# A change to a kernel

A Trainium2 kernel in raw Bass. Each change is traced through the code before it is run; then its result is given, and at the end why.

## The inputs

The reference program's inputs, by name, type and shape:

~~~text
L0_attn_hidden_states: float32 [8, 512, 256]
L0_attn_Wq: float32 [256, 256]
L0_attn_Wk: float32 [256, 256]
L0_attn_Wv: float32 [256, 256]
L0_attn_Wb: float32 [4, 256]
L0_attn_conv_q: float32 [256, 4]
L0_attn_conv_k: float32 [256, 4]
L0_attn_conv_v: float32 [256, 4]
L0_attn_fir_s: float32 [4, 64, 3]
L0_attn_fir_m: float32 [4, 64, 15]
L0_attn_fir_l: float32 [4, 64, 63]
L0_attn_gate_w: float32 [4, 5, 256]
L0_attn_gate_b: float32 [4, 5]
L0_attn_log_temp: float32 [4, 1]
L0_attn_eps_param: float32 [4, 1]
L0_attn_norm_w: float32 [64]
L0_attn_Wo: float32 [256, 256]
L0_ffn_weight: float32 [256, 256]
L0_ffn_aux_weight1: float32 [256, 256]
L0_ffn_aux_weight2: float32 [256, 256]
L0_ffn_bias: float32 [256]
L1_attn_Wq: float32 [256, 1024]
L1_attn_bq: float32 [1024]
L1_attn_Wkv: float32 [256, 256]
L1_attn_bkv: float32 [256]
L1_attn_Wo: float32 [1024, 256]
L1_ffn_Wr: float32 [48, 256]
L1_ffn_W1: float32 [48, 4, 256, 256]
L1_ffn_b1: float32 [48, 4, 256]
L1_ffn_W2: float32 [48, 4, 256, 64]
L1_ffn_b2: float32 [48, 4, 64]
L2_attn_Wq: float32 [256, 256]
L2_attn_Wk: float32 [256, 256]
L2_attn_Wv: float32 [256, 256]
L2_attn_Wo: float32 [256, 256]
L2_attn_q_scale: float32 [16]
L2_attn_k_scale: float32 [16]
L2_ffn_w_gate: int32 [768, 256]
L2_ffn_w_up: int32 [768, 256]
L2_ffn_w_down: int32 [256, 768]
L3_attn_W_in: float32 [1024, 256]
L3_attn_W_conv: float32 [512, 1, 4]
L3_attn_b_conv: float32 [512]
L3_attn_W_xproj: float32 [48, 512]
L3_attn_W_dt: float32 [512, 16]
L3_attn_b_dt: float32 [512]
L3_attn_A_log: float32 [512, 16]
L3_attn_D: float32 [512]
L3_attn_W_out: float32 [256, 512]
L3_ffn_w_router: float32 [256, 8]
L3_ffn_w1: float32 [8, 256, 512]
L3_ffn_w3: float32 [8, 256, 512]
L3_ffn_w2: float32 [8, 512, 256]
L3_ffn_ws1: float32 [256, 512]
L3_ffn_ws3: float32 [256, 512]
L3_ffn_ws2: float32 [512, 256]
~~~

## The kernel

This version passes the check below. Parts that the changes do not touch are left out, as marked.

~~~python
from contextlib import ExitStack
import math
import numpy as np
import concourse.bass as bass
from concourse import mybir
P = 128
NB = 8
L = 512
D = 256
NT = L // P
KD = D // P
EPS = 1e-5
# ... lines 13 to 17 left out
I32 = mybir.dt.int32
U32 = mybir.dt.uint32
BF16 = mybir.dt.bfloat16
STAGES = (0, 1, 2, 3, 4, 5, 6, 7)
class Scope:
# ... lines 23 to 29 left out
    def sb(self, name, shape, dt=F32):
        return self.ctx.enter_context(self.nc.sbuf_tensor(f"{self.stage}_{name}", shape, dt))
    def ps(self, name, shape, dt=F32):
        return self.ctx.enter_context(self.nc.psum_tensor(f"{self.stage}_{name}", shape, dt))
    def sem(self, name):
        s = self.ctx.enter_context(self.nc.semaphore(f"{self.stage}_{name}"))
        self.sems.append(s)
        return s
    def clear(self):
        for s in self.sems:
            self.nc.sync.sem_clear(s)
        self.nc.all_engine_barrier(sem_only=True)
class Chain:
    def __init__(self, eng, sem):
        self.eng, self.sem, self.n = eng, sem, 0
    def link(self, ins):
        self.n += 1
        ins.then_inc(self.sem, 1)
        self.eng.wait_ge(self.sem, self.n)
# ... lines 49 to 52 left out
        self.xn = sc.sb("xn", [P, NT, D])
        self.xnT = sc.sb("xnT", [P, KD, L])
        self.stat = sc.sb("stat", [P, NT, 6])
        self.mv = sc.sb("mv", [P, NT, 2])
        self.rstd = sc.sb("rstd", [P, NT])
        self.ystat = sc.sb("ystat", [P, NT, 6])
        self.ymv = sc.sb("ymv", [P, NT, 2])
        self.yrstd = sc.sb("yrstd", [P, NT])
        self.ynm = sc.sb("ynm", [P, NT])
        self.yn = sc.sb("yn", [P, NT, D])
        self.x_in = sc.sem("x_in")
        self.xr_in = sc.sem("xr_in")
        self.var_ready = sc.sem("var_ready")
        self.rstd_ready = sc.sem("rstd_ready")
        self.xn_ready = sc.sem("xn_ready")
        self.xnT_ready = sc.sem("xnT_ready")
        self.y_var_ready = sc.sem("y_var_ready")
        self.y_scale_ready = sc.sem("y_scale_ready")
        self.yn_ready = sc.sem("yn_ready")
# ... lines 72 to 76 left out
def norm_in_vector(nc, dve, n, link):
    dve.wait_ge(n.x_in, 16)
    for t in range(NT):
        last = nc.vector.bn_stats(n.stat[:, t, :], n.x[:, t, :])
    link(last)
    for t in range(NT):
        last = nc.vector.bn_aggr(n.mv[:, t, :], n.stat[:, t, :])
# ... lines 84 to 88 left out
def norm_in_pool(nc, pool, n, eps):
    pool.wait_ge(n.var_ready, 1)
    nc.gpsimd.tensor_scalar(n.rstd[:, :], n.mv[:, :, 1], EPS, None, ALU.add).then_inc(n.rstd_ready, 1)
    pool.wait_ge(n.rstd_ready, 1)
    nc.gpsimd.tensor_tensor(n.rstd[:, :], n.rstd[:, :], eps.minus_half[:, 0:NT], ALU.pow).then_inc(n.rstd_ready, 1)
def norm_in_tensor(nc, pe, n, xT_ps, ident):
    for t in range(NT):
        pe.wait_ge(n.xn_ready, t + 1)
        for k in range(KD):
            last = nc.tensor.transpose(xT_ps[k][:, t * P:(t + 1) * P], n.xn[:, t, k * P:(k + 1) * P], ident[:, :])
    last.then_inc(n.xT_ps_ready, 1)
def norm_in_evacuate(nc, act, n, xT_ps):
    act.wait_ge(n.xT_ps_ready, 1)
    for k in range(KD):
        nc.scalar.activation(n.xnT[:, k, :], xT_ps[k][:, :], ACT.Copy).then_inc(n.xnT_ready, 1)
def norm_out_vector(nc, dve, n, link, y):
    for t in range(NT):
        last = nc.vector.bn_stats(n.ystat[:, t, :], y(t))
    link(last)
    for t in range(NT):
        last = nc.vector.bn_aggr(n.ymv[:, t, :], n.ystat[:, t, :])
    last.then_inc(n.y_var_ready, 1)
def norm_out_scalar(nc, act, n, y):
    act.wait_ge(n.y_scale_ready, 3)
    for t in range(NT):
        nc.scalar.activation(n.yn[:, t, :], y(t), ACT.Identity, bias=n.ynm[:, t:t + 1],
                             scale=n.yrstd[:, t:t + 1]).then_inc(n.yn_ready, 1)
def norm_out_pool(nc, pool, n, eps):
    pool.wait_ge(n.y_var_ready, 1)
    nc.gpsimd.tensor_scalar(n.yrstd[:, :], n.ymv[:, :, 1], EPS, None, ALU.add)
    nc.gpsimd.tensor_scalar(n.ynm[:, :], n.ymv[:, :, 0], -1.0, None, ALU.mult).then_inc(n.y_scale_ready, 1)
# ... lines 120 to 123 left out
    nc.gpsimd.tensor_tensor(n.ynm[:, :], n.ynm[:, :], n.yrstd[:, :], ALU.mult).then_inc(n.y_scale_ready, 1)
    pool.wait_ge(n.xr_in, 16)
    for t in range(NT):
        pool.wait_ge(n.yn_ready, t + 1)
        nc.gpsimd.tensor_tensor(n.yn[:, t, :], n.yn[:, t, :], n.xr[:, t, :], ALU.add).then_inc(n.x_out, 1)
def norm_out_store(sp, n, dst, b):
    sp.wait_ge(n.x_out, NT)
    sp.dma_start(rows(dst)[b], n.yn[:, :, :]).then_inc(n.x_stored, 16)
    sp.wait_ge(n.x_stored, 16)
def load_rows(sp, n, src, b):
    sp.dma_start(n.xr[:, :, :], rows(src)[(b + NB - 1) & (NB - 1)]).then_inc(n.xr_in, 16)
    sp.dma_start(n.x[:, :, :], rows(src)[(b + 1) & (NB - 1)]).then_inc(n.x_in, 16)
def last_norm(nc, sc, n, src, dst, c, y, dch):
    with nc.Block() as block:
        @block.sync
        def _(sp):
            sp.dma_start(n.xr[:, :, :], rows(src)[NB - 1]).then_inc(n.xr_in, 16)
            norm_out_store(sp, n, dst, NB - 1)
        @block.vector
        def _(dve):
            norm_out_vector(nc, dve, n, Chain(dve, dch).link, y)
        @block.scalar
        def _(act):
            norm_out_scalar(nc, act, n, y)
        @block.gpsimd
        def _(pool):
            norm_out_pool(nc, pool, n, c)
    sc.clear()
def first_norm(nc, sc, n, src, c, xT_ps, dch, y):
    with nc.Block() as block:
        @block.sync
        def _(sp):
            sp.dma_start(n.x[:, :, :], rows(src)[0]).then_inc(n.x_in, 16)
        @block.vector
        def _(dve):
            link = Chain(dve, dch).link
            for t in range(NT):
                last = nc.vector.memset(y(t), 0.0)
            link(last)
            norm_in_vector(nc, dve, n, link)
        @block.gpsimd
        def _(pool):
            norm_in_pool(nc, pool, n, c)
        @block.tensor
        def _(pe):
            norm_in_tensor(nc, pe, n, xT_ps, c.ident)
        @block.scalar
        def _(act):
            norm_in_evacuate(nc, act, n, xT_ps)
    sc.clear()
class Consts:
    pass
def constants(nc, ctx):
    c = Consts()
    c.ident = ctx.enter_context(nc.sbuf_tensor("ident", [P, P], F32))
    c.minus_half = ctx.enter_context(nc.sbuf_tensor("minus_half", [P, 64], F32))
# ... lines 180 to 186 left out
    with nc.Block() as block:
        @block.gpsimd
        def _(pool):
            nc.gpsimd.memset(c.ident[:, :], 0.0)
# ... lines 191 to 195 left out
            nc.gpsimd.memset(c.minus_half[:, :], -0.5).then_inc(const_done, 1)
            pool.wait_ge(const_done, 1)
            for ident in (c.ident, c.ident16):
                nc.gpsimd.affine_select(out=ident[:, :], in_=ident[:, :], compare_op=ALU.not_equal, fill=1.0,
# ... lines 200 to 203 left out
                                    base=0, pattern=[[1, P]], channel_multiplier=-1).then_inc(const_done, 1)
            pool.wait_ge(const_done, 5)
    return c
def norm_in_vector_stats(nc, dve, n, link):
    dve.wait_ge(n.x_in, 16)
    for t in range(NT):
        last = nc.vector.bn_stats(n.stat[:, t, :], n.x[:, t, :])
    link(last)
    for t in range(NT):
        last = nc.vector.bn_aggr(n.mv[:, t, :], n.stat[:, t, :])
    last.then_inc(n.var_ready, 1)
def norm_in_vector_scale(nc, dve, n):
    dve.wait_ge(n.rstd_ready, 2)
    for t in range(NT):
        nc.vector.tensor_scalar(n.xn[:, t, :], n.x[:, t, :], n.mv[:, t, 0:1], n.rstd[:, t:t + 1],
                                ALU.subtract, ALU.mult).then_inc(n.xn_ready, 1)
def scores_in(nc, act, b, z, lg, pL, first, second):
    act.wait_ge(z["lg_ps"], b + 1)
    part, at = (first, b) if b < NB // 2 else (second, b - NB // 2)
    nc.scalar.activation(lg[part, at * L:(at + 1) * L], pL[b % 2][part, :], ACT.Copy).then_inc(z["lg_ready"], 1)
def add_rows(nc, pool, b, ring, z, out, res):
    pool.wait_ge(z["sum_ready"], b + 1)
# ... lines 226 to 391 stand in the diff
    JH = H // P
    NE = E + 1
    T = NB * L
    TT = T // P
    TILES = T * TOP // P + E - 1
    W_ROW = D + 1
    RING = 4
    XRING = 8
    DEEP = 4
    BLANK = (TILES + 2) // 3
    slots_d = nc.dram_tensor("top2_slots", [TILES * P, W_ROW], F32, kind="Internal").ap()
    done_d = nc.dram_tensor("top2_done", [TOP * T + TILES * P, D], F32, kind="Internal").ap()
    with Scope(nc, "top2") as sc:
        w1 = sc.sb("w1", [P, NE * KD, H])
        w3 = sc.sb("w3", [P, NE * KD, H])
        w2 = sc.sb("w2", [P, NE * JH, D])
        wr = sc.sb("wr", [P, KD, E])
        xall = sc.sb("xall", [P, TT, W_ROW])
        xT_sh = sc.sb("xT_sh", [P, NB, KD * L])
        x_in = sc.sb("x_in", [P, 2, NT, D])
        flat_in = x_in[:, :, :, :].rearrange("p a t d -> p a (t d)")
        g, hT = (flat_in[:, i, :].rearrange("p (a l) -> p a l", a=2) for i in range(2))
        stat = sc.sb("stat", [P, 2, NT, 6])
        mv = sc.sb("mv", [P, 2, NT, 2])
        rstd = sc.sb("rstd", [P, 2, NT])
# ... lines 417 to 437 left out
        of_tile_i = sc.sb("of_tile_i", [P, TILES], I32)
        slot = [sc.sb(f"slot{i}", [P, TT], U32) for i in range(TOP)]
        token = sc.sb("token", [P, TT], U32)
        bank = [sc.ps(f"bank{k}", [P, L]) for k in range(8)]
        sems = ("w_in", "var_ready", "rstd_ready", "xn_ready", "xT_ps", "xT_ready", "r_ps", "max_ready",
                "exp_ready", "picked_ready", "rank_ps", "slot_ready", "id_ready", "tile_ready", "spare_in", "sent",
                "gu_ps", "g_ready", "h_ready", "y_ps", "sh_ready", "xg_ps", "xgT_ready", "t_gu_ps",
                "t_g_ready", "t_h_ready", "hT_ps", "hT_ready", "t_y_ps", "t_y_ready",
                "sum_ready", "y_var", "y_scale", "yn_ready", "x_out", "dch", "pch", "consts", "blank")
# ... lines 447 to 453 left out
        rows_of = lambda a: a.rearrange("(b p t) d -> b p t d", t=NT, p=P)
        rows_in = lambda a: a.rearrange("b (p t) d -> b p t d", t=NT)
        blanks = [(i * BLANK, min((i + 1) * BLANK, TILES), t.rearrange("p a d -> p (a d)")[:, 0:BLANK * W_ROW]
                   .rearrange("p (i d) -> p i d", d=W_ROW)) for i, t in enumerate((w1, w3, w2))]
# ... lines 458 to 472 left out
        with nc.Block() as block:
            @block.sync
            def _(sp):
                sp.dma_start(wr[:, :, :], w["L3_ffn_w_router"].rearrange("(k p) e -> p k e", p=P)).then_inc(wr_in, 16)
                for b in range(NB):
                    if b >= 2:
                        sp.wait_ge(z["xn_ready"], b - 1)
                    sp.dma_start(x_in[:, b % 2, :, :], rows_in(src)[b]).then_inc(x_ready[b % 2], 16)
# ... lines 481 to 515 left out
            def _(dve):
                link = Chain(dve, z["dch"]).link
                def stats(b):
# ... lines 519 to 525 left out
                def scale(b):
                    dve.wait_ge(z["rstd_ready"], 2 * (b + 1))
                    for t in range(NT):
                        last = nc.vector.tensor_scalar(xall[:, b * NT + t, 0:D], x_in[:, b % 2, t, :], mv[:, b % 2, t, 0:1],
                                                       rstd[:, b % 2, t:t + 1], ALU.subtract, ALU.mult)
                    last.then_inc(z["xn_ready"], 1)
# ... lines 532 to 598 left out
                def product(j):
                    dve.wait_ge(z["t_g_ready"], j + 1)
                    if j >= 2:
                        dve.wait_ge(z["hT_ps"], j - 1)
                    nc.vector.tensor_tensor(g[:, j % 2, :], g[:, j % 2, :], bank[2 + j % 2][:, :], ALU.mult)\
                        .then_inc(z["t_h_ready"], 1)
                def turned(j):
                    dve.wait_ge(z["hT_ps"], j + 1)
                    if j >= 2:
                        dve.wait_ge(z["t_y_ps"], j - 1)
                    nc.vector.tensor_copy(hT[:, j % 2, :], bank[4][:, :]).then_inc(z["hT_ready"], 1)
# ... lines 610 to 638 left out
            def _(act):
# ... lines 640 to 665 left out
                def out(j):
                    act.wait_ge(z["t_y_ps"], j + 1)
                    if j >= RING:
                        act.wait_ge(y_sent[j % RING], 16 * (j // RING))
                    nc.scalar.activation(y[:, j % RING, :], bank[6 + j % 2][:, 0:D], ACT.Copy).then_inc(z["t_y_ready"], 1)
# ... lines 671 to 683 left out
                for b in range(NB):
                    act.wait_ge(z["y_scale"], 3 * (b + 1))
                    for t in range(NT):
                        last = nc.scalar.activation(shared(b)[:, t, :], shared(b)[:, t, :], ACT.Identity,
                                                    bias=nm[:, b % 2, t:t + 1], scale=rstd[:, b % 2, t:t + 1])
                    last.then_inc(z["yn_ready"], 1)
            @block.tensor
            def _(pe):
# ... lines 692 to 764 left out
                def up(j):
# ... lines 766 to 775 left out
                def down(j):
# ... lines 777 to 796 left out
            def _(pool):
                def add_rows(b):
                    pool.wait_ge(z["yn_ready"], b + 1)
                    nc.gpsimd.tensor_tensor(xres[:, b, :, :], xres[:, b, :, :], shared(b), ALU.add).then_inc(z["x_out"], 1)
# ... lines 801 to 868 left out
def stage_mqa(nc, w, src, dst, c):
    DH = w["L1_attn_Wkv"].shape[1] // 2
    H = w["L1_attn_Wq"].shape[1] // DH
    SCALE = float(np.float32(1.0 / np.sqrt(DH)))
    units = [(h, q) for h in range(H) for q in range(NT)]
    with Scope(nc, "mqa") as sc:
# ... lines 875 to 894 left out
        pY = sc.ps("pY", [P, NT, D])
        w_in = sc.sem("w_in")
# ... lines 897 to 912 left out
        with nc.Fori(0, NB) as b:
            with nc.Block() as block:
                @block.sync
                def _(sp):
                    load_rows(sp, n, src, b)
                    norm_out_store(sp, n, dst, (b + NB - 1) & (NB - 1))
                @block.vector
                def _(dve):
                    link = Chain(dve, dch).link
                    norm_out_vector(nc, dve, n, link, lambda t: pY[:, t, :])
                    for i in range(H + 1):
                        dve.wait_ge(proj_ps, i + 1)
                        out, bias = (kT[:, :], bk[:, 0:1]) if i == 0 else (qT[:, i - 1, :], bq[:, i - 1:i])
# ... lines 926 to 941 left out
                    def evacuate(u):
# ... lines 943 to 958 left out
                def _(act):
# ... lines 960 to 963 left out
                    for u, (h, q) in enumerate(units):
# ... lines 965 to 967 left out
                        nc.scalar.activation(prob[:, u % 3, 0:(q + 1) * P], pS[u % 2][:, 0:(q + 1) * P], ACT.Exp,
                                             bias=nmax[:, u:u + 1], accum_out=rsum[:, u:u + 1]).then_inc(exp_ready, 1)
# ... lines 970 to 1039 left out
def stage_silu_mha(nc, w, src, dst, c):
    H = w["L2_attn_q_scale"].shape[0]
    DH = D // H
# ... lines 1043 to 1046 left out
    NG = H // G
    KS = 6 * DH
    QT = 2 * D // P
    MAX_RING, RING, BUF, LEAD = 2, 3, 8, 16
    max_units = [(0, 0, 4), (1, 0, 2), (1, 2, 2)] + [(q, h, 1) for q in (2, 3) for h in range(G)]
    weight_units = [(k, h, 1) for k in (0, 1) for h in range(G)] + [(2, 0, 2), (2, 2, 2), (3, 0, 4)]
    NU = len(weight_units)
# ... lines 1054 to 1057 left out
    HOLD = 2
# ... lines 1059 to 1098 left out
        wt = {s: sc.sb("w" + s, [P, KD, D]) for s in "qkv"}
# ... lines 1100 to 1103 left out
        xn = sc.sb("xn", [P, NT, D])
        xnT = sc.sb("xnT", [P, KD, L])
        stat = sc.sb("stat", [P, NT, 6])
        mv = sc.sb("mv", [P, NT, 2])
        rstd = sc.sb("rstd", [P, NT])
        ystat = sc.sb("ystat", [P, NT, 6])
        ymv = sc.sb("ymv", [P, NT, 2])
        yrstd = sc.sb("yrstd", [P, NT])
        ynm = sc.sb("ynm", [P, NT])
        yn = sc.sb("yn", [P, NT, D])
# ... lines 1114 to 1134 left out
        pX = [sc.ps(f"pX{k}", [P, L]) for k in range(2)]
# ... lines 1136 to 1147 left out
        x_in = [sc.sem(f"x_in{i}") for i in range(2)]
# ... lines 1149 to 1156 left out
        def turned(j):
            return pM[j % MAX_RING][KS:, 0:L // 2].bitcast(BF16)
# ... lines 1159 to 1167 left out
                def load_x(b):
                    if b >= 2:
                        sp.wait_ge(xn_done, 2 * (b - 1))
                    sp.dma_start(x[:, b % 2, :, :], rows(src)[b]).then_inc(x_in[b % 2], 16)
# ... lines 1172 to 1389 left out
                def evacuate(out, kind, b, i, fn=ACT.Copy):
                    act.wait_ge(x_ps, uses[kind, b, i] + 1)
                    return nc.scalar.activation(out, bank(kind, b, i)[:, :], fn)
# ... lines 1393 to 1444 left out
                def raw_y(b, i):
                    if b:
                        act.wait_ge(y_st, 16 * b)
                    evacuate(yn[:, 2 * i:2 * i + 2, :].rearrange("p t d -> p (t d)"), "y", b, i).then_inc(yn_ready, 1)
                def y_norm(b, i):
                    act.wait_ge(y_scale, 3 * (b + 1))
                    for t in (2 * i, 2 * i + 1):
                        last = nc.scalar.activation(yn[:, t, :], yn[:, t, :], ACT.Identity, bias=ynm[:, t:t + 1],
                                                    scale=yrstd[:, t:t + 1])
                    last.then_inc(yn_ready, 1)
# ... lines 1455 to 1571 left out
                        last = nc.tensor.transpose(turned(ring["turn", n])[:, q * P:(q + 1) * P], nmax16[:, q, :], c.ident16[:, :])
# ... lines 1573 to 1647 left out
                def rstds(b):
                    pool.wait_ge(var_ready, 2 * (b + 1))
                    nc.gpsimd.tensor_scalar(rstd[:, :], mv[:, :, 1], EPS, None, ALU.add).then_inc(rstd_ready, 1)
                    pool.wait_ge(rstd_ready, 2 * b + 1)
                    nc.gpsimd.tensor_tensor(rstd[:, :], rstd[:, :], c.minus_half[:, 0:NT], ALU.pow).then_inc(rstd_ready, 1)
# ... lines 1653 to 1671 left out
                def add_rows(b):
                    pool.wait_ge(yn_ready, 4 * (b + 1))
                    pool.wait_ge(xr_in, 16 * (b + 1))
                    nc.gpsimd.tensor_tensor(yn[:, :, :], yn[:, :, :], xr[:, :, :], ALU.add).then_inc(y_out, 1)
# ... lines 1676 to 1703 left out
def stage_mamba(nc, w, src, dst, c):
    DI, NS = w["L3_attn_A_log"].shape
    R = w["L3_attn_W_dt"].shape[0]
    CONV = w["L3_attn_W_conv"].shape[2]
# ... lines 1708 to 1712 left out
    NU = CT // PAIR * HALF
# ... lines 1714 to 1732 left out
        xn = sc.sb("xn", [P, NT, D])
        xnT = sc.sb("xnT", [P, KD, L])
        stat = sc.sb("stat", [P, NT, 6])
        mv = sc.sb("mv", [P, NT, 2])
        rstd = sc.sb("rstd", [P, NT])
        ystat = sc.sb("ystat", [P, NT, 6])
        ymv = sc.sb("ymv", [P, NT, 2])
        yrstd = sc.sb("yrstd", [P, NT])
        ynm = sc.sb("ynm", [P, NT])
        yn = sc.sb("yn", [P, NT, D])
# ... lines 1743 to 1754 left out
        pB = [sc.ps(f"pB{k}", [P, L]) for k in range(2)]
        pX = [sc.ps(f"pX{k}", [P, L]) for k in range(2)]
# ... lines 1757 to 1761 left out
        x_in, xr_in = ([sc.sem(f"{s}{i}") for i in range(2)] for s in ("x_in", "xr_in"))
        x_free = [sc.sem(f"x_free{i}") for i in range(2)]
        c_in = [sc.sem(f"c_in{i}") for i in range(RC)]
        y_st = sc.sem("y_st")
# ... lines 1766 to 2206 left out
                    nc.gpsimd.tensor_scalar(rstd[:, :], mv[:, :, 1], EPS, None, ALU.add).then_inc(z["rstd_ready"], 1)
# ... lines 2208 to 2245 left out
                    nc.gpsimd.tensor_scalar(ynm[:, :], ymv[:, :, 0], -1.0, None, ALU.mult).then_inc(z["y_scale"], 1)
# ... lines 2247 to 2250 left out
                    nc.gpsimd.tensor_tensor(ynm[:, :], ynm[:, :], yrstd[:, :], ALU.mult).then_inc(z["y_scale"], 1)
# ... lines 2252 to 2294 left out
    E, S, _, M = w["L1_ffn_W1"].shape
# ... lines 2296 to 2304 left out
    XR, WR, GR, YR, OR = 4, 5, 4, 4, 3
# ... lines 2306 to 2309 left out
    first, second = slice(0, E), slice(SECOND, ROWS)
# ... lines 2311 to 2315 left out
        xn = sc.sb("xn", [P, XR, NT, D])
        xnT = sc.sb("xnT", [P, 2, KD, L])
        stat = sc.sb("stat", [P, 2, NT, 6])
        mv = sc.sb("mv", [P, 2, NT, 2])
        rstd = sc.sb("rstd", [P, 2, NT])
# ... lines 2321 to 2341 left out
        hT = sc.sb("hT", [P, 2, S * MT, P])
# ... lines 2343 to 2359 left out
        x_in, w_in, o_in, o_st = (ring(s, n) for s, n in (("x_in", XR), ("w_in", WR), ("o_in", OR), ("o_st", OR)))
# ... lines 2361 to 2694 left out
    H = w["L0_attn_Wb"].shape[1]
# ... lines 2696 to 2721 left out
        wt = {s: sc.sb("w" + s, [P, KD, D]) for s in "qkvo"}
        wg = sc.sb("wg", [P, KD, P])
# ... lines 2724 to 2743 left out
        gate = sc.sb("gate", [P, 2, NCH, H, NG])
# ... lines 2745 to 2751 left out
        stat = sc.sb("stat", [P, 2, NT, 6])
        mv = sc.sb("mv", [P, 2, NT, 2])
        rstd = sc.sb("rstd", [P, 2, NT])
        ss = sc.sb("ss", [P, 4 * H])
        ystat = sc.sb("ystat", [P, 2, 6])
        ymv = sc.sb("ymv", [P, 2, 2])
        yrstd = sc.sb("yrstd", [P, 2])
        ynm = sc.sb("ynm", [P, 2])
# ... lines 2760 to 2768 left out
        x, xn, xnT, acc, sq2, v_t = (take(2, NT, D), take(2, NT, D), take(2, KD, L), take(2, KD, L), take(2, KD, L),
                                     take(KD, NCH, P))
# ... lines 2771 to 2774 left out
        uw, attn, attnT, og, otok, xtok, yn, sqo, oT = (
            take(4, 2 * D), take(2, H, P), take(3, H, P), take(2, 4, D), take(2, 4, D), take(2, 4, D), take(2, 2, D),
            take(4, D), take(2, KD, 2, P))
# ... lines 2778 to 2798 left out
        x_in, w_st, g_st, te_in, o_in, xr_in, y_st = (
            ring(s, 2) for s in ("x_in", "w_st", "g_st", "te_in", "o_in", "xr_in", "y_st"))
# ... lines 2801 to 2810 left out
        def rows_of(ap, hf, bb, first, n):
            return ap[HB * hf + bb].rearrange("(k i) d -> i k d", i=CH)[:, first:first + n, :]
# ... lines 2813 to 2879 left out
            def _(act):
                act.wait_ge(z["w_in"], 16 * LOADS)
                nc.scalar.activation(gtemp[:, :], gtemp[:, :], ACT.Exp, scale=-1.0).then_inc(z["setup"], 1)
# ... lines 2883 to 3675 left out
                        nc.gpsimd.tensor_scalar(ynm[:, :], ymv[:, :, 0], -1.0, None, ALU.mult).then_inc(z["y_scale"], 1)
# ... lines 3677 to 3680 left out
                        nc.gpsimd.tensor_tensor(ynm[:, :], ynm[:, :], yrstd[:, :], ALU.mult).then_inc(z["y_scale"], 1)
# ... lines 3682 to 3732 left out
        src = w["L0_attn_hidden_states"]
# ... lines 3734 to 3759 left out
~~~

## The check

Each version is built for the chip and then run in the instruction-level simulator with its race detector on. The run must end, and the outputs must be finite and agree with the reference within bounds. A version can fail by a data race, a semaphore race, a deadlock, NaN or inf, wrong values, a read of memory that it has not written, or a refusal by the build. The simulator fills memory that was never written with NaN and refuses most reads of bytes that still belong to an earlier tile.

## Change 1, to the kernel above

~~~diff
--- before.py
+++ after.py
@@ -226,166 +226,432 @@
     nc.gpsimd.tensor_tensor(out[:, b % ring, :, :], out[:, b % ring, :, :], res[:, b % ring, :, :], ALU.add)\
         .then_inc(z["o_done"], 1)
 def stage_tanh_mlp(nc, w, src, dst, c):
+    XR = 6
+    rows_of = lambda a: a.rearrange("b (p t) d -> b p t d", t=NT)
     with Scope(nc, "mlp") as sc:
-        n = Norm(sc)
         wt = [sc.sb(f"w{i}", [P, KD, D]) for i in range(3)]
         bias = sc.sb("bias", [P, D])
+        x = sc.sb("x", [P, XR, NT, D])
+        xn = sc.sb("xn", [P, NT, D])
+        xnT = sc.sb("xnT", [P, KD, L])
         hT = [sc.sb(f"hT{i}", [P, KD, L]) for i in range(2)]
-        y = sc.sb("y", [P, NT, D])
+        stat = sc.sb("stat", [P, NT, 6])
+        mv = sc.sb("mv", [P, NT, 2])
+        rstd = sc.sb("rstd", [P, NT])
+        ystat = sc.sb("ystat", [P, NT, 6])
+        ymv = sc.sb("ymv", [P, NT, 2])
+        yrstd = sc.sb("yrstd", [P, NT])
+        ynm = sc.sb("ynm", [P, NT])
+        yn = sc.sb("yn", [P, 2, NT, D])
+        pX = [sc.ps(f"pX{k}", [P, L]) for k in range(KD)]
         pA = [sc.ps(f"pA{k}", [P, L]) for k in range(KD)]
         pB = [sc.ps(f"pB{k}", [P, L]) for k in range(KD)]
         pY = sc.ps("pY", [P, NT, D])
-        w_in = sc.sem("w_in")
+        (w_in, var_ready, rstd_ready, xn_done, xT_ps, xnT_ready, a_ps, a_ready, b_ps, b_ready, c_ps, y_biased, y_tanh, y_var,
+         y_scale, yn_ready, y_out, y_st, dch) = (
+            sc.sem(s) for s in ("w_in", "var_ready", "rstd_ready", "xn_done", "xT_ps", "xnT_ready", "a_ps", "a_ready", "b_ps",
+                                "b_ready", "c_ps", "y_biased", "y_tanh", "y_var", "y_scale", "yn_ready", "y_out", "y_st",
+                                "dch"))
+        x_in = [sc.sem(f"x_in{i}") for i in range(XR)]
         with nc.Block() as block:
             @block.sync
             def _(sp):
+                def load_x(b):
+                    if b >= XR:
+                        sp.wait_ge(y_out, b - XR + 1)
+                    sp.dma_start(x[:, b % XR, :, :], rows_of(src)[b]).then_inc(x_in[b % XR], 16)
+                load_x(0)
                 for i, name in enumerate(("L0_ffn_weight", "L0_ffn_aux_weight1", "L0_ffn_aux_weight2")):
                     sp.dma_start(wt[i][:, :, :], w[name].rearrange("(k p) d -> p k d", p=P)).then_inc(w_in, 16)
                 sp.dma_start(bias[:, :], w["L0_ffn_bias"][None, :].to_broadcast([P, D])).then_inc(w_in, 16)
-                sp.wait_ge(w_in, 64)
-        h_ps = sc.sem("h_ps")
-        h_ready = sc.sem("h_ready")
-        yb_ready = sc.sem("yb_ready")
-        y_ready = sc.sem("y_ready")
-        dch = sc.sem("dch")
-        first_norm(nc, sc, n, src, c, pA, dch, lambda t: y[:, t, :])
-        with nc.Fori(0, NB) as b:
-            with nc.Block() as block:
-                @block.sync
-                def _(sp):
-                    load_rows(sp, n, src, b)
-                    norm_out_store(sp, n, dst, (b + NB - 1) & (NB - 1))
-                @block.vector
-                def _(dve):
-                    link = Chain(dve, dch).link
-                    norm_out_vector(nc, dve, n, link, lambda t: y[:, t, :])
-                    norm_in_vector(nc, dve, n, link)
-                    dve.wait_ge(h_ps, 3)
-                    dve.wait_ge(n.yn_ready, NT)
-                    for t in range(NT):
-                        nc.vector.tensor_tensor(y[:, t, :], pY[:, t, :], bias[:, :], ALU.add).then_inc(yb_ready, 1)
-                @block.scalar
-                def _(act):
-                    for i, ps in enumerate((pB, pA)):
-                        act.wait_ge(h_ps, i + 1)
+                for b in range(1, XR):
+                    load_x(b)
+                for b in range(NB):
+                    sp.wait_ge(y_out, b + 1)
+                    sp.dma_start(rows_of(dst)[b], yn[:, b % 2, :, :]).then_inc(y_st, 16)
+                    if b + XR < NB:
+                        load_x(b + XR)
+                sp.wait_ge(y_st, 16 * NB)
+            @block.vector
+            def _(dve):
+                link = Chain(dve, dch).link
+                def stats(b):
+                    dve.wait_ge(x_in[b % XR], 16 * (b // XR + 1))
+                    if b:
+                        dve.wait_ge(xn_done, b)
+                    for t in range(NT):
+                        last = nc.vector.bn_stats(stat[:, t, :], x[:, b % XR, t, :])
+                    link(last)
+                    for t in range(NT):
+                        last = nc.vector.bn_aggr(mv[:, t, :], stat[:, t, :])
+                    last.then_inc(var_ready, 1)
+                def scale(b):
+                    dve.wait_ge(rstd_ready, 2 * (b + 1))
+                    if b:
+                        dve.wait_ge(xT_ps, b)
+                    for t in range(NT):
+                        last = nc.vector.tensor_scalar(xn[:, t, :], x[:, b % XR, t, :], mv[:, t, 0:1], rstd[:, t:t + 1],
+                                                       ALU.subtract, ALU.mult)
+                    last.then_inc(xn_done, 1)
+                def biased(b):
+                    dve.wait_ge(c_ps, b + 1)
+                    if b >= 2:
+                        dve.wait_ge(y_st, 16 * (b - 1))
+                    if b == 0:
+                        dve.wait_ge(w_in, 64)
+                    nc.vector.tensor_tensor(yn[:, b % 2, :, :], pY[:, :, :], bias[:, :].unsqueeze(1).to_broadcast([P, NT, D]),
+                                            ALU.add).then_inc(y_biased, 1)
+                def y_stats(b):
+                    dve.wait_ge(y_tanh, b + 1)
+                    if b:
+                        dve.wait_ge(y_scale, 3 * b)
+                    for t in range(NT):
+                        last = nc.vector.bn_stats(ystat[:, t, :], yn[:, b % 2, t, :])
+                    link(last)
+                    for t in range(NT):
+                        last = nc.vector.bn_aggr(ymv[:, t, :], ystat[:, t, :])
+                    last.then_inc(y_var, 1)
+                stats(0)
+                scale(0)
+                stats(1)
+                for i in range(NB + 4):
+                    if i + 1 < NB:
+                        scale(i + 1)
+                    if 0 <= i - 2 < NB:
+                        biased(i - 2)
+                    if 0 <= i - 3 < NB:
+                        y_stats(i - 3)
+                    if i + 2 < NB:
+                        stats(i + 2)
+            @block.scalar
+            def _(act):
+                def evacuate(out, ps, arrived, left, b):
+                    act.wait_ge(arrived, b + 1)
+                    for k in range(KD):
+                        last = nc.scalar.activation(out[:, k, :], ps[k][:, :], ACT.Copy)
+                    last.then_inc(left, 1)
+                def turned(b):
+                    if b:
+                        act.wait_ge(a_ps, b)
+                    evacuate(xnT, pX, xT_ps, xnT_ready, b)
+                def first(b):
+                    if b:
+                        act.wait_ge(b_ps, b)
+                    evacuate(hT[0], pA, a_ps, a_ready, b)
+                def second(b):
+                    if b:
+                        act.wait_ge(c_ps, b)
+                    evacuate(hT[1], pB, b_ps, b_ready, b)
+                def third(b):
+                    act.wait_ge(y_biased, b + 1)
+                    nc.scalar.activation(yn[:, b % 2, :, :], yn[:, b % 2, :, :], ACT.Tanh).then_inc(y_tanh, 1)
+                def y_norm(b):
+                    act.wait_ge(y_scale, 3 * (b + 1))
+                    for t in range(NT):
+                        last = nc.scalar.activation(yn[:, b % 2, t, :], yn[:, b % 2, t, :], ACT.Identity, bias=ynm[:, t:t + 1],
+                                                    scale=yrstd[:, t:t + 1])
+                    last.then_inc(yn_ready, 1)
+                turned(0)
+                for i in range(NB + 5):
+                    if i < NB:
+                        first(i)
+                    if i + 1 < NB:
+                        turned(i + 1)
+                    if 0 <= i - 1 < NB:
+                        second(i - 1)
+                    if 0 <= i - 3 < NB:
+                        y_norm(i - 3)
+                    if 0 <= i - 2 < NB:
+                        third(i - 2)
+            @block.tensor
+            def _(pe):
+                def turn(b):
+                    pe.wait_ge(xn_done, b + 1)
+                    if b:
+                        pe.wait_ge(xnT_ready, b)
+                    for k in range(KD):
+                        for t in range(NT):
+                            last = nc.tensor.transpose(pX[k][:, t * P:(t + 1) * P], xn[:, t, k * P:(k + 1) * P], c.ident[:, :])
+                    last.then_inc(xT_ps, 1)
+                def layer(i, b, a, ps, ready, used, done):
+                    pe.wait_ge(ready, b + 1)
+                    if b:
+                        pe.wait_ge(used, b)
+                    for m in range(KD):
                         for k in range(KD):
-                            nc.scalar.activation(hT[i][:, k, :], ps[k][:, :], ACT.Copy).then_inc(h_ready, 1)
-                    norm_out_scalar(nc, act, n, lambda t: y[:, t, :])
-                    act.wait_ge(yb_ready, NT)
-                    nc.scalar.activation(y[:, :, :], y[:, :, :], ACT.Tanh).then_inc(y_ready, 1)
-                    norm_in_evacuate(nc, act, n, pA)
-                @block.tensor
-                def _(pe):
-                    for i, (a, ps) in enumerate(((n.xnT, pB), (hT[0], pA))):
-                        if i == 1:
-                            pe.wait_ge(h_ready, KD)
-                        for m in range(KD):
-                            for k in range(KD):
-                                last = nc.tensor.matmul(ps[m][:, :], wt[i][:, k, m * P:(m + 1) * P], a[:, k, :],
-                                                        start=(k == 0), stop=(k == KD - 1))
-                        last.then_inc(h_ps, 1)
-                    pe.wait_ge(h_ready, 2 * KD)
+                            last = nc.tensor.matmul(ps[m][:, :], wt[i][:, k, m * P:(m + 1) * P], a[:, k, :],
+                                                    start=(k == 0), stop=(k == KD - 1))
+                    last.then_inc(done, 1)
+                def out(b):
+                    pe.wait_ge(b_ready, b + 1)
+                    if b:
+                        pe.wait_ge(y_biased, b)
                     for t in range(NT):
                         for k in range(KD):
                             last = nc.tensor.matmul(pY[:, t, :], hT[1][:, k, t * P:(t + 1) * P], wt[2][:, k, :],
                                                     start=(k == 0), stop=(k == KD - 1))
-                    last.then_inc(h_ps, 1)
-                    norm_in_tensor(nc, pe, n, pA, c.ident)
-                @block.gpsimd
-                def _(pool):
-                    norm_out_pool(nc, pool, n, c)
-                    norm_in_pool(nc, pool, n, c)
-            sc.clear()
-        last_norm(nc, sc, n, src, dst, c, lambda t: y[:, t, :], dch)
+                    last.then_inc(c_ps, 1)
+                turn(0)
+                pe.wait_ge(w_in, 64)
+                for i in range(NB + 2):
+                    if i < NB:
+                        layer(0, i, xnT, pA, xnT_ready, a_ready, a_ps)
+                    if i + 1 < NB:
+                        turn(i + 1)
+                    if 0 <= i - 1 < NB:
+                        layer(1, i - 1, hT[0], pB, a_ready, b_ready, b_ps)
+                    if 0 <= i - 2 < NB:
+                        out(i - 2)
+            @block.gpsimd
+            def _(pool):
+                def rstds(b):
+                    pool.wait_ge(var_ready, b + 1)
+                    nc.gpsimd.tensor_scalar(rstd[:, :], mv[:, :, 1], EPS, None, ALU.add).then_inc(rstd_ready, 1)
+                    pool.wait_ge(rstd_ready, 2 * b + 1)
+                    nc.gpsimd.tensor_tensor(rstd[:, :], rstd[:, :], c.minus_half[:, 0:NT], ALU.pow).then_inc(rstd_ready, 1)
+                def y_scales(b):
+                    pool.wait_ge(y_var, b + 1)
+                    if b:
+                        pool.wait_ge(yn_ready, b)
+                    nc.gpsimd.tensor_scalar(yrstd[:, :], ymv[:, :, 1], EPS, None, ALU.add)
+                    nc.gpsimd.tensor_scalar(ynm[:, :], ymv[:, :, 0], -1.0, None, ALU.mult).then_inc(y_scale, 1)
+                    pool.wait_ge(y_scale, 3 * b + 1)
+                    nc.gpsimd.tensor_tensor(yrstd[:, :], yrstd[:, :], c.minus_half[:, 0:NT], ALU.pow).then_inc(y_scale, 1)
+                    pool.wait_ge(y_scale, 3 * b + 2)
+                    nc.gpsimd.tensor_tensor(ynm[:, :], ynm[:, :], yrstd[:, :], ALU.mult).then_inc(y_scale, 1)
+                def add_rows(b):
+                    pool.wait_ge(yn_ready, b + 1)
+                    nc.gpsimd.tensor_tensor(yn[:, b % 2, :, :], yn[:, b % 2, :, :], x[:, b % XR, :, :], ALU.add).then_inc(y_out, 1)
+                rstds(0)
+                rstds(1)
+                for i in range(NB + 4):
+                    if i + 2 < NB:
+                        rstds(i + 2)
+                    if 0 <= i - 3 < NB:
+                        y_scales(i - 3)
+                        add_rows(i - 3)
+        sc.clear()
 def stage_int_swiglu(nc, w, src, dst, c):
     H = w["L2_ffn_w_gate"].shape[1]
     JH = H // P
-    scale = float(np.float32(1.0 / 127.0))
+    NU = NB * JH
+    XR = 4
+    scale_w = float(np.float32(1.0 / 127.0))
+    rows_of = lambda a: a.rearrange("b (p t) d -> b p t d", t=NT)
     with Scope(nc, "isw") as sc:
-        n = Norm(sc)
-        raw = sc.sb("raw", [P, KD * H], I32)
-        wg = sc.sb("wg", [P, KD, H])
-        wu = sc.sb("wu", [P, KD, H])
-        wd = sc.sb("wd", [P, JH, D])
+        sources = [(s, w["L2_ffn_w_" + s]) for s in ("gate", "up", "down")]
+        raw = sc.sb("raw", [P, 3, KD * H], I32)
+        wt = {s: sc.sb("w_" + s, [P, KD * H]) for s, _ in sources}
+        wg, wu = (wt[s][:, :].rearrange("p (k d) -> p k d", k=KD) for s in ("gate", "up"))
+        wd = wt["down"][:, :].rearrange("p (k d) -> p k d", k=JH)
+        x = sc.sb("x", [P, XR, NT, D])
+        xn = sc.sb("xn", [P, NT, D])
+        xnT = sc.sb("xnT", [P, 2, KD, L])
+        stat = sc.sb("stat", [P, NT, 6])
+        mv = sc.sb("mv", [P, NT, 2])
+        rstd = sc.sb("rstd", [P, NT])
+        ystat = sc.sb("ystat", [P, NT, 6])
+        ymv = sc.sb("ymv", [P, NT, 2])
+        yrstd = sc.sb("yrstd", [P, NT])
+        ynm = sc.sb("ynm", [P, NT])
+        yn = sc.sb("yn", [P, 2, NT, D])
         g = sc.sb("g", [P, 2, L])
-        hT = sc.sb("hT", [P, JH, L])
+        hT = sc.sb("hT", [P, 2, L])
         pX = [sc.ps(f"pX{k}", [P, L]) for k in range(KD)]
         pG = [sc.ps(f"pG{k}", [P, L]) for k in range(2)]
         pU = [sc.ps(f"pU{k}", [P, L]) for k in range(2)]
-        pY = sc.ps("pY", [P, NT, D])
-        w_in, w_ready = sc.sem("w_in"), sc.sem("w_ready")
-        gu_ps, g_ready, h_ready, y_ps, dch = (sc.sem(s) for s in ("gu_ps", "g_ready", "h_ready", "y_ps", "dch"))
-        sources = ((wg, w["L2_ffn_w_gate"]), (wu, w["L2_ffn_w_up"]), (wd, w["L2_ffn_w_down"]))
+        pY = [sc.ps(f"pY{k}", [P, L]) for k in range(2)]
+        (w_ready, var_ready, rstd_ready, xn_done, xT_ps, xnT_ready, gu_ps, g_ready, h_ready, down_ps, y_raw, y_var, y_scale,
+         yn_ready, y_out, y_st, dch) = (
+            sc.sem(s) for s in ("w_ready", "var_ready", "rstd_ready", "xn_done", "xT_ps", "xnT_ready", "gu_ps", "g_ready",
+                                "h_ready", "down_ps", "y_raw", "y_var", "y_scale", "yn_ready", "y_out", "y_st", "dch"))
+        x_in = [sc.sem(f"x_in{i}") for i in range(XR)]
+        w_in = [sc.sem(f"w_in{i}") for i in range(3)]
+        def y_at(b, t):
+            return yn[:, b % 2, t, :]
         with nc.Block() as block:
             @block.sync
             def _(sp):
-                for i, (t, a) in enumerate(sources):
-                    if i:
-                        sp.wait_ge(w_ready, i)
-                    sp.dma_start(raw[:, :].rearrange("p (k d) -> p k d", d=a.shape[1]),
-                                 a.rearrange("(k p) d -> p k d", p=P)).then_inc(w_in, 16)
+                def load_x(b):
+                    if b >= XR:
+                        sp.wait_ge(y_out, b - XR + 1)
+                    sp.dma_start(x[:, b % XR, :, :], rows_of(src)[b]).then_inc(x_in[b % XR], 16)
+                load_x(0)
+                for i, (s, a) in enumerate(sources):
+                    sp.dma_start(raw[:, i, :].rearrange("p (k d) -> p k d", d=a.shape[1]),
+                                 a.rearrange("(k p) d -> p k d", p=P)).then_inc(w_in[i], 16)
+                for b in range(1, XR):
+                    load_x(b)
+                for b in range(NB):
+                    sp.wait_ge(y_out, b + 1)
+                    sp.dma_start(rows_of(dst)[b], yn[:, b % 2, :, :]).then_inc(y_st, 16)
+                    if b + XR < NB:
+                        load_x(b + XR)
+                sp.wait_ge(y_st, 16 * NB)
             @block.vector
             def _(dve):
-                for i, (t, a) in enumerate(sources):
-                    dve.wait_ge(w_in, 16 * (i + 1))
-                    nc.vector.tensor_scalar(t[:, :, :].rearrange("p k d -> p (k d)"), raw[:, :], scale, None,
-                                            ALU.mult).then_inc(w_ready, 1)
-                dve.wait_ge(w_ready, 3)
+                link = Chain(dve, dch).link
+                def weights(i):
+                    dve.wait_ge(w_in[i], 16)
+                    nc.vector.tensor_scalar(wt[sources[i][0]][:, :], raw[:, i, :], scale_w, None, ALU.mult).then_inc(w_ready, 1)
+                def stats(b):
+                    dve.wait_ge(x_in[b % XR], 16 * (b // XR + 1))
+                    if b:
+                        dve.wait_ge(xn_done, b)
+                    for t in range(NT):
+                        last = nc.vector.bn_stats(stat[:, t, :], x[:, b % XR, t, :])
+                    link(last)
+                    for t in range(NT):
+                        last = nc.vector.bn_aggr(mv[:, t, :], stat[:, t, :])
+                    last.then_inc(var_ready, 1)
+                def scale(b):
+                    dve.wait_ge(rstd_ready, 2 * (b + 1))
+                    if b:
+                        dve.wait_ge(xT_ps, b)
+                    for t in range(NT):
+                        last = nc.vector.tensor_scalar(xn[:, t, :], x[:, b % XR, t, :], mv[:, t, 0:1], rstd[:, t:t + 1],
+                                                       ALU.subtract, ALU.mult)
+                    last.then_inc(xn_done, 1)
+                def product(u):
+                    dve.wait_ge(g_ready, u + 1)
+                    if u >= 2:
+                        dve.wait_ge(down_ps, u - 1)
+                    nc.vector.tensor_tensor(hT[:, u % 2, :], g[:, u % 2, :], pU[u % 2][:, :], ALU.mult).then_inc(h_ready, 1)
+                def y_stats(b):
+                    dve.wait_ge(y_raw, 2 * (b + 1))
+                    if b:
+                        dve.wait_ge(y_scale, 3 * b)
+                    for t in range(NT):
+                        last = nc.vector.bn_stats(ystat[:, t, :], y_at(b, t))
+                    link(last)
+                    for t in range(NT):
+                        last = nc.vector.bn_aggr(ymv[:, t, :], ystat[:, t, :])
+                    last.then_inc(y_var, 1)
+                stats(0)
+                scale(0)
+                weights(0)
+                weights(1)
+                stats(1)
+                weights(2)
+                for u in range(NU):
+                    b, j = u // JH, u % JH
+                    product(u)
+                    if j == 0 and b + 1 < NB:
+                        scale(b + 1)
+                    elif j == 1 and b:
+                        y_stats(b - 1)
+                    elif j == JH - 1 and b + 2 < NB:
+                        stats(b + 2)
+                y_stats(NB - 1)
+            @block.scalar
+            def _(act):
+                def turned(b):
+                    act.wait_ge(xT_ps, b + 1)
+                    if b >= 2:
+                        act.wait_ge(gu_ps, JH * (b - 1))
+                    for k in range(KD):
+                        last = nc.scalar.activation(xnT[:, b % 2, k, :], pX[k][:, :], ACT.Copy)
+                    last.then_inc(xnT_ready, 1)
+                def raw_y(b):
+                    act.wait_ge(down_ps, JH * (b + 1))
+                    if b >= 2:
+                        act.wait_ge(y_st, 16 * (b - 1))
+                    for i in range(2):
+                        nc.scalar.activation(yn[:, b % 2, 2 * i:2 * i + 2, :].rearrange("p t d -> p (t d)"), pY[i][:, :],
+                                             ACT.Copy).then_inc(y_raw, 1)
+                def y_norm(b):
+                    act.wait_ge(y_scale, 3 * (b + 1))
+                    for t in range(NT):
+                        last = nc.scalar.activation(y_at(b, t), y_at(b, t), ACT.Identity, bias=ynm[:, t:t + 1],
+                                                    scale=yrstd[:, t:t + 1])
+                    last.then_inc(yn_ready, 1)
+                turned(0)
+                for u in range(NU):
+                    b, j = u // JH, u % JH
+                    act.wait_ge(gu_ps, u + 1)
+                    if u >= 2:
+                        act.wait_ge(h_ready, u - 1)
+                    nc.scalar.activation(g[:, u % 2, :], pG[u % 2][:, :], ACT.Silu).then_inc(g_ready, 1)
+                    if j == 1 and b:
+                        raw_y(b - 1)
+                    elif j == 3 and b:
+                        y_norm(b - 1)
+                    elif j == 4 and b + 1 < NB:
+                        turned(b + 1)
+                raw_y(NB - 1)
+                y_norm(NB - 1)
+            @block.tensor
+            def _(pe):
+                def turn(b):
+                    pe.wait_ge(xn_done, b + 1)
+                    if b:
+                        pe.wait_ge(xnT_ready, b)
+                    for k in range(KD):
+                        for t in range(NT):
+                            last = nc.tensor.transpose(pX[k][:, t * P:(t + 1) * P], xn[:, t, k * P:(k + 1) * P], c.ident[:, :])
+                    last.then_inc(xT_ps, 1)
+                def up(u):
+                    b, j = u // JH, u % JH
+                    if j == 0:
+                        pe.wait_ge(xnT_ready, b + 1)
+                    if u == 0:
+                        pe.wait_ge(w_ready, 2)
+                    if u >= 2:
+                        pe.wait_ge(h_ready, u - 1)
+                    for wt_, ps in ((wg, pG), (wu, pU)):
+                        for k in range(KD):
+                            last = nc.tensor.matmul(ps[u % 2][:, :], wt_[:, k, j * P:(j + 1) * P], xnT[:, b % 2, k, :],
+                                                    start=(k == 0), stop=(k == KD - 1))
+                    last.then_inc(gu_ps, 1)
+                def down(u):
+                    b, j = u // JH, u % JH
+                    if u == 0:
+                        pe.wait_ge(w_ready, 3)
+                    if j == 0 and b:
+                        pe.wait_ge(y_raw, 2 * b)
+                    pe.wait_ge(h_ready, u + 1)
+                    for t in range(NT):
+                        last = nc.tensor.matmul(pY[t // 2][:, t % 2 * D:(t % 2 + 1) * D], hT[:, u % 2, t * P:(t + 1) * P],
+                                                wd[:, j, :], start=(j == 0 and t % 2 == 0), stop=(j == JH - 1),
+                                                skip_group_check=True)
+                    last.then_inc(down_ps, 1)
+                turn(0)
+                for u in range(NU):
+                    b, j = u // JH, u % JH
+                    up(u)
+                    if j == 3 and b + 1 < NB:
+                        turn(b + 1)
+                    if u:
+                        down(u - 1)
+                down(NU - 1)
+            @block.gpsimd
+            def _(pool):
+                def rstds(b):
+                    pool.wait_ge(var_ready, b + 1)
+                    nc.gpsimd.tensor_scalar(rstd[:, :], mv[:, :, 1], EPS, None, ALU.add).then_inc(rstd_ready, 1)
+                    pool.wait_ge(rstd_ready, 2 * b + 1)
+                    nc.gpsimd.tensor_tensor(rstd[:, :], rstd[:, :], c.minus_half[:, 0:NT], ALU.pow).then_inc(rstd_ready, 1)
+                def y_scales(b):
+                    pool.wait_ge(y_var, b + 1)
+                    if b:
+                        pool.wait_ge(yn_ready, b)
+                    nc.gpsimd.tensor_scalar(yrstd[:, :], ymv[:, :, 1], EPS, None, ALU.add)
+                    nc.gpsimd.tensor_scalar(ynm[:, :], ymv[:, :, 0], -1.0, None, ALU.mult).then_inc(y_scale, 1)
+                    pool.wait_ge(y_scale, 3 * b + 1)
+                    nc.gpsimd.tensor_tensor(yrstd[:, :], yrstd[:, :], c.minus_half[:, 0:NT], ALU.pow).then_inc(y_scale, 1)
+                    pool.wait_ge(y_scale, 3 * b + 2)
+                    nc.gpsimd.tensor_tensor(ynm[:, :], ynm[:, :], yrstd[:, :], ALU.mult).then_inc(y_scale, 1)
+                def add_rows(b):
+                    pool.wait_ge(yn_ready, b + 1)
+                    nc.gpsimd.tensor_tensor(yn[:, b % 2, :, :], yn[:, b % 2, :, :], x[:, b % XR, :, :], ALU.add).then_inc(y_out, 1)
+                rstds(0)
+                rstds(1)
+                for b in range(1, NB + 1):
+                    if b + 1 < NB:
+                        rstds(b + 1)
+                    y_scales(b - 1)
+                    add_rows(b - 1)
         sc.clear()
-        first_norm(nc, sc, n, src, c, pX, dch, lambda t: pY[:, t, :])
-        with nc.Fori(0, NB) as b:
-            with nc.Block() as block:
-                @block.sync
-                def _(sp):
-                    load_rows(sp, n, src, b)
-                    norm_out_store(sp, n, dst, (b + NB - 1) & (NB - 1))
-                @block.vector
-                def _(dve):
-                    link = Chain(dve, dch).link
-                    norm_out_vector(nc, dve, n, link, lambda t: pY[:, t, :])
-                    for j in range(JH):
-                        dve.wait_ge(g_ready, j + 1)
-                        nc.vector.tensor_tensor(hT[:, j, :], g[:, j % 2, :], pU[j % 2][:, :], ALU.mult)\
-                            .then_inc(h_ready, 1)
-                    norm_in_vector(nc, dve, n, link)
-                @block.scalar
-                def _(act):
-                    norm_out_scalar(nc, act, n, lambda t: pY[:, t, :])
-                    for j in range(JH):
-                        act.wait_ge(gu_ps, j + 1)
-                        if j >= 2:
-                            act.wait_ge(h_ready, j - 1)
-                        nc.scalar.activation(g[:, j % 2, :], pG[j % 2][:, :], ACT.Silu).then_inc(g_ready, 1)
-                    norm_in_evacuate(nc, act, n, pX)
-                @block.tensor
-                def _(pe):
-                    def down(j):
-                        if j == 0:
-                            pe.wait_ge(n.yn_ready, NT)
-                        pe.wait_ge(h_ready, j + 1)
-                        for t in range(NT):
-                            last = nc.tensor.matmul(pY[:, t, :], hT[:, j, t * P:(t + 1) * P], wd[:, j, :],
-                                                    start=(j == 0 and t % 2 == 0), stop=(j == JH - 1),
-                                                    skip_group_check=True)
-                        return last
-                    for j in range(JH):
-                        if j >= 2:
-                            pe.wait_ge(h_ready, j - 1)
-                        for wt, ps in ((wg, pG), (wu, pU)):
-                            for k in range(KD):
-                                last = nc.tensor.matmul(ps[j % 2][:, :], wt[:, k, j * P:(j + 1) * P], n.xnT[:, k, :],
-                                                        start=(k == 0), stop=(k == KD - 1))
-                        last.then_inc(gu_ps, 1)
-                        if j >= 1:
-                            down(j - 1)
-                    down(JH - 1).then_inc(y_ps, 1)
-                    norm_in_tensor(nc, pe, n, pX, c.ident)
-                @block.gpsimd
-                def _(pool):
-                    norm_out_pool(nc, pool, n, c)
-                    norm_in_pool(nc, pool, n, c)
-            sc.clear()
-        last_norm(nc, sc, n, src, dst, c, lambda t: pY[:, t, :], dch)
 def stage_moe_top2(nc, w, src, dst, c):
     E, H = w["L3_ffn_w1"].shape[0], w["L3_ffn_w1"].shape[2]
     TOP = 2
~~~

### Trace

1. Inventory of the diff.
 - `stage_tanh_mlp` setup: `x` becomes a ring of 6, `yn` a ring of 2, the rest single. PSUM is `pX`, `pA`, `pB` at two banks each plus `pY`. The semaphores are now monotone over the stage.
 - MLP sync, vector, scalar, tensor and pool bodies: `Fori` with clears becomes an unrolled software pipeline.
 - `stage_int_swiglu` setup: `raw` is [P, 3, KD*H], there is `x` ring 4, `xnT`, `g`, `hT`, `yn` ring 2, `pX`, `pG`, `pU`, `pY` at two banks each, `w_in` one semaphore per weight, and one `y_st`.
 - Swiglu bodies: one pipeline over `u` in `NU = NB * JH`.

2. PSUM room. MLP: 2+2+2 banks, and `pY` is 4*256*4 = 4096 bytes, so two banks, 8 in all. Swiglu: 2+2+2+2 = 8. Both fit exactly. MLP SBUF: `x` 24 KiB, `yn` 8, `xn`, `xnT` and both `hT` 4 each, weights 6, bias 1; small against the room. No total is formed for swiglu here.

3. MLP input side. `stats(b)` waits `x_in[b % XR] >= 16*(b//XR+1)` and `xn_done >= b`. b=0: x_in[0]>=16. b=6: x_in[0]>=32. `load_x(6)` waits `y_out >= 1`, after `add_rows(0)` read x[0]. Two loads on one x_in semaphore are therefore serialized by the consumer chain. Is `mv` overwritten early? `xn_done >= b` covers the last `tensor_scalar` of `scale(b-1)`, and `scale(b-1)` already waited for `rstd_ready` 2b, so Pool has read `mv`. `rstds(b)` follows `var_ready` b+1, which follows that same `xn_done`. Closed.

4. MLP progress, middle trip i=4. DVE: `scale(5)` needs rstd_ready 12, from Pool trip 3 `rstds(5)`, fed by `stats(5)` at the end of DVE trip 3. `biased(2)` needs c_ps 3 (`out(2)`, PE trip 4) and y_st 16 (store 0, after Pool trip 3). `y_stats(1)` needs y_tanh 2, from ACT trip 3 `third(1)`, which sits behind `y_norm(0)`; that needs y_scale 3 from Pool trip 3. `stats(6)` needs load 6, which follows y_out 1. PE `layer(0,4)` needs xnT_ready 5 and a_ready 4, both ACT trip 3. ACT `first(4)` needs b_ps 4, from PE trip 4 after `turn(5)`, which needs only `scale(5)`. No cycle. Last trips: `out(7)` at i=9, `biased(7)` at 9, `y_stats(7)` at 10, `y_norm(7)` at 10; all ranges reach them.

5. MLP reuse of PSUM and `hT`. `layer(0,b)` waits a_ready b before rewriting `pA`; `first(b)` waits b_ps b before rewriting `hT[0]`; `second(b)` waits c_ps b; `out(b)` waits y_biased b before `pY`. `turn(b)` waits xnT_ready b. Each released resource has its matching wait. The two-bank `pY` read by VectorE has one PSUM input and one SBUF input, which is legal.

6. MLP stores share one `y_st` over two `yn` slots. Can `biased(b)`, waiting `y_st >= 16*(b-1)`, count increments of store b-1 instead of store b-2? Store b-1 needs y_out b, so `add_rows(b-1)`, so `y_stats(b-1)`. In DVE trip i=b+2, `biased(i-2)` comes before `y_stats(i-3)`. The wait has therefore passed before store b-1 can be issued. For b=2: store 1 needs `y_stats(1)`, behind `biased(2)`. The wait sees store 0 alone. Stores 6 and 7 may overlap, but the final wait is the full 128. Closed by that program order.

7. Swiglu weights. Three loads may be in flight together, each with its own `w_in[i]`, waited at 16. `up(0)` waits w_ready 2, `down(0)` waits 3. Each goes to its own third of `raw`. The views hold KD*H = 2H = JH*256 elements. Closed.

8. Swiglu unit pipeline. u=0: `up(0)` waits xnT_ready 1 and w_ready 2. u=2: `up(2)` waits h_ready 1, so product 0 has read `pU[0]` and, through g_ready, Silu has read `pG[0]`. ACT waits h_ready u-1 before g[u%2]; `product(u)` waits down_ps u-1 before hT[u%2]. In `down`, `start` is set only for j==0 and even t: for t=1 the bank bits are clear and the write overwrites, as the Trainium skill's PSUM page describes for groups in disjoint columns of one bank. `raw_y(b-1)` precedes `down` of the next block by y_raw 2b. Closed.

9. Swiglu progress for block b, with JH above 4. DVE `scale(b+1)` at j=0 needs `rstds(b+1)`, fed by `stats(b+1)` at the end of block b-1. PE `turn(b+1)` at j=3, ACT `turned(b+1)` at j=4, consistent. `y_stats(b-1)` at j=1 needs `raw_y(b-1)`, issued after Silu j=1; that needs down_ps 8b in an 8-unit case, reached in PE step j=0. Pool loop b gives y_scale 3b for `y_norm(b-1)` at j=3. No cycle appears. At a `JH` of 4 the j==4 branch would never run.

10. Swiglu stores. SP: `sp.wait_ge(y_out, b + 1)`, then the store `.then_inc(y_st, 16)`, with no wait on an earlier store. ACT: `if b >= 2: act.wait_ge(y_st, 16 * (b - 1))` in `raw_y(b)`. Question of step 6 again, b=2: the wait is y_st>=16, meant for store 0. Store 1 needs y_out 2, hence `y_norm(1)`, which ACT issues in block 2 at j==3. `raw_y(2)` is issued in block 3 at j==1, later. The order is the reverse of the MLP's.

11. Does anything else hold store 1 until store 0 has landed? Back from y_out 2: `add_rows(1)`, yn_ready 2, y_scale 6, `y_stats(1)`, y_raw 4, `raw_y(1)`, which has no y_st wait because b<2. The SP path runs store 0, `load_x(4)`, wait y_out 2, store 1, again without y_st. Nothing does. For b=4 the same: store 3 follows `raw_y(3)`, which waited 32 and so covers stores 0 and 1, not store 2.

12. So two stores can be in flight on one semaphore when ACT waits for 16. The Trainium skill's DMA page says that each store's 16 comes from engines finishing independently, that two in-flight DMAs sharing one semaphore can fill the count for each other, and that same-queue DMAs do not complete in order. With 12 from store 0 and 4 from store 1 the wait passes, and `raw_y(2)` writes yn[0] under store 0. The fault is first in the wait; the write over `yn` is its consequence.

13. Remaining places: `x_in[b % XR]` with XR=4 is serialized by y_out as in step 3; final `sp.wait_ge(y_st, 16 * NB)` counts everything; `y_scales(b)` waits yn_ready b before yrstd and ynm; `y_stats(b)` waits y_scale 3b before ymv.

14. Weighing. The MLP closes. The one open item is `y_st` in `stage_int_swiglu`: a wait that increments of two unordered stores can meet, from b=2 on. In a run's timing store 0 probably lands long before, so values would be right, but a detector judging by order should flag the wait. The forecast is a semaphore race; the residual doubt is whether the detector takes stores on one queue as ordered.

Verdict before the run: it fails with a semaphore race (chance of passing: 27 in 100).

### Result

The version failed with a semaphore race.

~~~text
SemaphoreRace: Activation (I-22004) waits for semaphore $250 isw_y_st >= 16, which can be met by SP (I-21517) (incremented it to 16) and also by SP (I-21521) (incremented it to 32): on hardware the wait may pass after either.
~~~

## Trying a fix

Steps 10 to 12 of the trace found this fault. The message's wait on `isw_y_st` >= 16 is `raw_y(2)`; SP's increments to 16 and 32 are stores 0 and 1. The repair must order store 1's increments after store 0's, which one SP wait does without another semaphore.

~~~diff
--- before.py
+++ after.py
@@ -485,4 +485,6 @@
                 for b in range(NB):
                     sp.wait_ge(y_out, b + 1)
+                    if b:
+                        sp.wait_ge(y_st, 16 * b)
                     sp.dma_start(rows_of(dst)[b], yn[:, b % 2, :, :]).then_inc(y_st, 16)
                     if b + XR < NB:
~~~

Store b now follows the full 16 * b, so increments that `raw_y` does not count come after those it does. SP waits only for stores already issued, which adds no cycle and no semaphore. The MLP's `biased(b)` passes its wait before store b-1 is issued, so it stays. The remaining risk is a second fault hidden behind this one in the swiglu pipeline. Chance of passing: 88 in 100.

The patched version passed the check.

The pass confirms the cause and the forecast; the patched version was not run on a chip. The patch cures the fault but adds more order than needed: stores 0 and 1 read different `yn` slots and can no longer overlap, and loads from `load_x(5)` on queue behind that wait. The cause's "must order store 1's increments after store 0's" is too strict: a semaphore per slot would also separate the counts. No other printed place needs mending.

## Why change 1 failed

The deciding rule is in the message and in the Trainium skill's DMA page: each store's 16 comes from engines that finish independently, and two DMAs in flight can fill a shared count. Before the change, `sp.wait_ge(n.x_stored, 16)` straight after each store protected these lines. A chip can be harmed, because `raw_y(2)` may overwrite `yn[:, 0]` while store 0 still reads it (not run).

The trace in hindsight. The forecast was right, and steps 10 and 12 decided it. Step 4 is false in a detail: "after `turn(5)`, which needs only `scale(5)`". `turn(5)` also runs `pe.wait_ge(xnT_ready, b)`, so it needs xnT_ready 5, from `turned(4)` in ACT trip 3; the progress finding stands. Step 11 is also false in a detail: `raw_y(3)` waiting for 32 does not cover stores 0 and 1, because store 2 needs only `y_norm(2)`, issued in block 3 at `j == 3`, before `raw_y(3)` in block 4 at `j == 1`, so its increments can fill that count too; the finding stands. Step 9 assumed `JH` above 4 and an 8-unit case. Step 14's doubt is settled for this wait: the detector does not take the increments of these two stores on one queue as ordered. Step 6's closing of the MLP holds by program order, and the patched version passed with the MLP's `y_st` lines untouched.

To carry over. When stores from a ring of slots share one DMA semaphore, check whether the next store can be issued before the wait meant for the earlier one has passed. If it can, use a semaphore per slot, make the next store wait for the earlier one, or order the next store after that wait, as the MLP does.
